# A change to a kernel

A Trainium2 kernel in raw Bass. Each change is traced through the code before it is run; then its result is given, and at the end why.

## The inputs

From the reference program:

~~~python
kernel_name = 'mk_gnn_ffn_d2_gnn_r32_921f54'
~~~

The reference program's inputs, by name, type and shape:

~~~text
x: float32 [3125, 256]
src: int32 [50000]
dst: int32 [50000]
edge_type_8: int32 [50000]
node_type_4: int32 [3125]
L0_gnn_W_qkv: float32 [256, 768]
L0_gnn_b_qkv: float32 [768]
L0_gnn_W_out: float32 [256, 256]
L0_gnn_b_out: float32 [256]
L0_ffn_gamma: float32 [256]
L0_ffn_beta: float32 [256]
L0_ffn_Wr: float32 [256, 8]
L0_ffn_br: float32 [8]
L0_ffn_W1: float32 [8, 256, 512]
L0_ffn_b1: float32 [8, 512]
L0_ffn_W2: float32 [8, 512, 256]
L0_ffn_b2: float32 [8, 256]
L1_gnn_k_linears: float32 [4, 256, 256]
L1_gnn_q_linears: float32 [4, 256, 256]
L1_gnn_v_linears: float32 [4, 256, 256]
L1_gnn_a_linears: float32 [4, 256, 256]
L1_gnn_relation_att: float32 [8, 4, 64, 64]
L1_gnn_relation_msg: float32 [8, 4, 64, 64]
L1_gnn_relation_pri: float32 [8, 4]
L1_gnn_skip: float32 [4]
L1_ffn_W_gat: float32 [256, 16]
L1_ffn_att_src: float32 [4, 4]
L1_ffn_att_dst: float32 [4, 4]
L1_ffn_b_gat: float32 [16]
L1_ffn_ln_gamma: float32 [16]
L1_ffn_ln_beta: float32 [16]
L1_ffn_W1: float32 [4, 256, 512]
L1_ffn_b1: float32 [4, 512]
L1_ffn_W2: float32 [4, 512, 256]
L1_ffn_b2: float32 [4, 256]
L1_ffn_edge_index: int32 [2, 32768]
~~~

## The kernel

This version passes the check below. Parts that the changes do not touch are left out, as marked.

~~~python
from contextlib import ExitStack, contextmanager
import numpy as np
import concourse.bass as bass
from concourse import mybir
P = 128
N, D = 3125, 256
NT = 25
NP = NT * P
GROUP = 5
E0 = 50000
ET = 392
ETP = 400
# ... lines 13 to 15 left out
SP_ = 512
U = 16
Q = 4
S = U // Q
# ... lines 20 to 25 stand in the diff
ALU = mybir.AluOpType
ACT = mybir.ActivationFunctionType
AX = mybir.AxisListType.X
F32, I32, BF = mybir.dt.float32, mybir.dt.int32, mybir.dt.bfloat16
class Chain:
    def __init__(self, eng, sem, start=0, base=None):
        self.eng, self.sem, self.n, self.base = eng, sem, start, base
    def mark(self, ins):
        ins.then_inc(self.sem, 1)
        self.n += 1
    def sync(self):
        self.eng.wait_ge(self.sem, self.n if self.base is None else self.base + self.n)
    def __call__(self, ins):
        self.mark(ins)
        self.sync()
# ... lines 41 to 45 left out
    def sem(self, name):
        self.nsem += 1
        self.sems.append(self.nc.alloc_semaphore(name=f"{name}_{self.nsem}"))
        return self.sems[-1]
    @contextmanager
    def block(self):
        with self.nc.Block() as block:
            yield block
        self.nc.clear_and_free_semaphores(self.sems)
        self.nc.all_engine_barrier()
        self.sems = []
    def sb(self, ctx, name, shape, dt=F32):
        self.nsem += 1
        return ctx.enter_context(self.nc.sbuf_tensor(f"{name}_{self.nsem}", shape, dt))
# ... lines 60 to 64 left out
def bc(ap, shape):
    return ap.to_broadcast(list(shape))
# ... lines 67 to 75 left out
    k.mask_pos = k.sb(ctx, "mask_pos", [P, GT], I32)
    k.glo = k.sb(ctx, "glo", [P, GT])
    k.ghi = k.sb(ctx, "ghi", [P, GT])
    k.mean = k.sb(ctx, "mean", [P, NT])
    k.rstd = k.sb(ctx, "rstd", [P, NT])
    k.stats = k.sb(ctx, "stats", [P, NT, 6])
    k.tmp1 = k.sb(ctx, "tmp1", [P, NT])
    k.tmp2 = k.sb(ctx, "tmp2", [P, NT])
    k.eps = k.sb(ctx, "eps", [P, 1])
# ... lines 85 to 87 left out
    k.v_d = k.dram("v_d", [NP, D])
# ... lines 89 to 94 left out
    k.mask_d = k.dram("mask_d", [NP * NP, 1], BF)
# ... lines 96 to 107 left out
def structure(k):
    nc, io = k.nc, k.io
    with ExitStack() as c:
        rows = k.sb(c, "rows", [100, 3, 4, P], I32)
# ... lines 112 to 126 left out
        nt_i = k.sb(c, "nt_i", [P, NP], I32)
        gd_f = k.sb(c, "gd_f", [P, GT])
        gs_f = k.sb(c, "gs_f", [P, GT])
        lo_i = k.sb(c, "lo_i", [P, GT], I32)
        pc = k.ps(c, "pc")
# ... lines 132 to 137 stand in the diff
            def _(sp):
                for j, name in enumerate(("src_rows", "rel_rows", "dst_rows")):
                    sp.dma_start(rows[:, j, :, :], io[name].rearrange("(p c) e -> p c e", c=4)).then_inc(s_load, 16)
                sp.dma_start(dst0[:, :], io["dst_t"]).then_inc(s_load, 16)
                sp.dma_start(nt_i[:, :], row_bc(io["ntype"], P)).then_inc(s_load, 16)
                sp.dma_start(gsrc[:, :], io["gsrc_t"]).then_inc(s_gload, 16)
                sp.dma_start(gdst[:, :], io["gdst_t"]).then_inc(s_gload, 16)
                sp.dma_start(k.x[:, :, :], io["x"].rearrange("(t p) d -> p t d", p=P)).then_inc(s_gload, 16)
# ... lines 146 to 174 left out
            def _(e):
# ... lines 176 to 184 left out
                e.sem_inc(s_rec, 1)
# ... lines 186 to 190 left out
                e.sem_inc(s_cnt, 1)
# ... lines 192 to 205 left out
                done(e.tensor_tensor(brow[:, :], sidx[0:1, 0:SP_], blk[0:1, 0:SP_], ALU.subtract))
                done(e.tensor_copy(k.step_etile[:, LAG:], brow[:, :]))
                done(e.tensor_tensor(sidx[:, SP_:], sidx[:, SP_:], blk[:, SP_:], ALU.subtract))
# ... lines 209 to 214 stand in the diff
                                                got[:, j, 2 * P:3 * P], ALU.mult, ALU.add))
                e.sem_inc(s_loc, 1)
                for j in range(4):
                    e.wait_ge(s_tr, 2 + j)
                    cols = slice(P * j, P * j + P)
                    done(e.tensor_copy(k.step_src[:, cols], pt[j][:, 0:P]))
# ... lines 221 to 227 stand in the diff
                done(e.tensor_copy(k.glo[:, :], lo_i[:, :]))
                done(e.tensor_copy(gd_f[:, :], gdst[:, 0:GT]))
                done(e.tensor_tensor(k.ghi[:, :], gd_f[:, :], k.glo[:, :], ALU.subtract))
                done(e.tensor_scalar(k.ghi[:, :], k.ghi[:, :], 1.0 / P, None, ALU.mult))
                done(e.tensor_copy(gs_f[:, :], gsrc[:, 0:GT]))
                done(e.scalar_tensor_tensor(k.mask_pos[:, :], gd_f[:, :], float(NP), gs_f[:, :], ALU.mult, ALU.add))
            @block.tensor
            def _(pe):
                pe.wait_ge(s_cnt, 1)
                pe.matmul(pc[:, 0:NT - 1], ones[:, :], low[:, :], start=True, stop=True).then_inc(s_tr, 1)
                pe.wait_ge(s_const, 2)
                pe.wait_ge(s_got, 64)
                for j in range(4):
# ... lines 241 to 258 stand in the diff
            done(e.tensor_scalar(k.mean[:, :], k.mean[:, :], 0.5, None, ALU.mult))
            done(e.tensor_tensor(k.tmp1[:, :], me, mo, ALU.subtract))
# ... lines 261 to 275 stand in the diff
    return 0 if j == 0 else 1
def project0(k, qres):
    nc, io = k.nc, k.io
    with ExitStack() as c:
        w = k.sb(c, "wqkv", [P, 2, 3 * D])
        b = k.sb(c, "bqkv", [P, 3 * D])
        xn = k.sb(c, "xn", [P, GROUP, D])
# ... lines 283 to 291 left out
        with k.block() as block:
            @block.sync
            def _(sp):
                sp.dma_start(w[:, :, :], io["W_qkv"].rearrange("(c p) n -> p c n", p=P)).then_inc(s_w, 16)
                sp.dma_start(b[:, :], row_bc(io["b_qkv"], P)).then_inc(s_w, 16)
                with sp.Fori(0, NT // GROUP) as i:
                    for j in range(GROUP):
                        sp.wait_ge(s_out, i * GROUP + j + 1)
                        for n in range(2):
                            sp.dma_start(dst[n][:, bass.ds(i * GROUP + j, 1), :].rearrange("p a b -> p (a b)"),
                                         stage[:, j, n * D:(n + 1) * D]).then_inc(s_sto[j], 16)
                for j in range(GROUP):
                    sp.wait_ge(s_sto[j], 32 * (NT // GROUP))
            @block.vector
            def _(e):
                e.wait_ge(s_w, 32)
                def norm(i, j, first):
# ... lines 309 to 311 left out
                    e.tensor_scalar(xn[:, j, :], tile_of(k.x, t), k.mean[:, bass.ds(t, 1)],
                                    k.rstd[:, bass.ds(t, 1)], ALU.subtract, ALU.mult).then_inc(s_xn, 1)
                def emit(i, j, first):
# ... lines 315 to 318 left out
                    e.tensor_tensor(tile_of(qres, t), pb[j % 2][:, 0:256], b[:, 0:256], ALU.add).then_inc(s_va, 1)
# ... lines 320 to 331 left out
            def _(a):
                def turn(i, first):
                    for j in range(GROUP):
                        t = i * GROUP + j
                        a.wait_ge(s_tr, t + 1)
                        if not first:
                            a.wait_ge(s_mm, t - GROUP + 1)
                        a.activation(xt[:, j, :, :], pt[j % 2][:, 0:256].rearrange("p (c n) -> p c n", c=2),
                                     ACT.Copy).then_inc(s_xt, 1)
                turn(0, True)
                with a.Fori(1, NT // GROUP) as i:
                    turn(i, False)
# ... lines 344 to 375 left out
def edge_scores(k, score, qres, idx_all, k_d, k_rows, heads):
    nc = k.nc
    TURNS = STEPS // U
    with ExitStack() as c:
# ... lines 380 to 384 left out
        idx = k.sb(c, "idx", [P, S, Q], I32)
# ... lines 386 to 392 left out
            def _(g):
                with g.Fori(0, TURNS) as i:
                    for b in range(S):
                        g.wait_ge(s_idx, i * S + b + 1)
                        g.sem_inc(s_let, 1)
                        for r in range(Q):
                            g.indirect_dma_start(kv[:, b, r, :], None, k_d,
                                                 bass.IndirectOffsetOnAxis(idx[:, b, r:r + 1], 0),
                                                 bounds_check=k_rows - 1, oob_is_err=True).then_inc(s_g[b], 16)
            @block.sync
            def _(sp):
                def fetch(n, b):
                    sp.dma_start(loc[:, b, :], row_bc(k.loc_d.rearrange("s e -> (s e)")[bass.ds(n * (Q * P), Q * P)], P)
                                 ).then_inc(s_l[b], 16)
                for b in range(2):
                    fetch(b, b)
                with sp.Fori(1, STEPS // (2 * Q)) as i:
                    for b in range(2):
                        sp.wait_ge(s_hot, i * 2 + b - 1)
                        fetch(i * 2 + b, b)
            @block.tensor
            def _(pe):
                load = registers(k, pe, k.step_block, NT - 1, "node")
                with pe.Fori(0, TURNS) as i:
                    node = load(i * U + LAG)
                    for j in range(S):
                        n, b = i * S + j, j % 2
                        pe.wait_ge(s_hot, n + 1)
                        pe.wait_ge(s_prod, n + 1)
                        for r in range(Q):
                            ins = pe.matmul(pq[b][:, r * D:(r + 1) * D], hot[:, b, r * P:(r + 1) * P],
                                            tile_of(qres, node[j * Q + r]), start=True, stop=True)
                        ins.then_inc(s_q, 1)
# ... lines 426 to 480 left out
def softmax_numerators(k, score, ex, scale, vv, idx, v_d, v_idx, v_rows):
    nc, io = k.nc, k.io
    L = CG * P
    with ExitStack() as c:
# ... lines 485 to 499 left out
        s_key, s_t, s_st, s_v, s_ends, s_e8, s_m8, s_full = [k.sem(x) for x in
# ... lines 501 to 505 left out
        with k.block() as block:
# ... lines 507 to 543 left out
            def _(g):
                g.wait_ge(s_idx, 1)
                for b in range(S):
                    for r in range(Q):
                        g.indirect_dma_start(vv[:, b, r, :], None, v_d,
                                             bass.IndirectOffsetOnAxis(idx[:, b, r:r + 1], 0),
                                             bounds_check=v_rows - 1, oob_is_err=True).then_inc(s_vv, 16)
# ... lines 551 to 571 left out
            def _(e):
                done = Chain(e, s_v)
                e.tensor_copy(idx[:, :, :], v_idx[:, 0:U].rearrange("p (b r) -> p b r", b=S)).then_inc(s_idx, 1)
# ... lines 575 to 581 left out
                e.sem_inc(s_sc, 1)
# ... lines 583 to 594 left out
                e.sem_inc(s_ends, 1)
                done(e.tensor_scalar(far[:, :], keyf, keyf[:, 0:1], -BIG, ALU.not_equal, ALU.mult))
                done(e.tensor_scalar(key[:, :], keyf, keyf[:, L - 1:L], -BIG, ALU.not_equal, ALU.mult))
# ... lines 598 to 600 left out
                done(e.memset(n8[:, :], -BIG))
                done(e.tensor_tensor(n8[:, 1:2 * CH], k8[:, 1:], k8[:, 0:2 * CH - 1], ALU.not_equal))
                done(e.tensor_scalar(n8[:, 1:2 * CH], n8[:, 1:2 * CH], -BIG, None, ALU.mult))
                segment_max((m8[:, :], k8[:, :]), n8, m8, 2 * CH)
                e.sem_inc(s_m8, 1)
                e.wait_ge(s_full, 32)
                done(e.scalar_tensor_tensor(top[:, :], far[:, :], full[:, 0:1], top[:, :], ALU.add, ALU.max))
# ... lines 608 to 614 stand in the diff
    with ExitStack() as c:
        msg = k.sb(c, "msg", [P, 2, Q, W])
        gap = k.sb(c, "gap", [P, 2, Q, P])
        pick = k.sb(c, "pick", [P, 2, Q, P])
        pm = [k.ps(c, f"pm{i}") for i in range(2 * Q)]
# ... lines 620 to 626 stand in the diff
                    for b in range(S):
                        g.wait_ge(s_idx, i * S + b + 1)
                        g.sem_inc(s_let, 1)
                        for r in range(Q):
                            g.indirect_dma_start(vv[:, b, r, :], None, v_d,
                                                 bass.IndirectOffsetOnAxis(idx[:, b, r:r + 1], 0),
                                                 bounds_check=v_rows - 1, oob_is_err=True).then_inc(s_g[b], 16)
            @block.scalar
            def _(a):
                with a.Fori(0, TURNS) as i:
                    for j in range(S):
                        n, b = i * S + j, j % 2
                        a.wait_ge(s_pick, n + 1)
                        for r in range(Q):
                            ins = a.activation(gap[:, b, r, :], k.iota[:, :], ACT.Abs,
                                               bias=k.step_neg[:, bass.ds(n * Q + r, 1)])
                        ins.then_inc(s_gap, 1)
                        a.wait_ge(s_gap, n + 1)
                        a.wait_ge(s_mm, n + 1)
                        a.activation(pick[:, b, :, :], gap[:, b, :, :], ACT.Relu, scale=-1.0, bias=k.one[:, 0:1]
# ... lines 647 to 652 stand in the diff
                e.sem_inc(s_acc, 1)
                e.sem_inc(s_pick, 2)
                def make(n, j, i, first):
                    b = j % 2
                    e.wait_ge(s_mm, n + 1)
                    w = ex[:, bass.ds(n * Q, Q), :]
# ... lines 659 to 661 left out
                    e.tensor_tensor(msg[:, b, :, 0:D].rearrange("p r (h d) -> p r h d", h=heads),
# ... lines 663 to 665 left out
                def next_indices(n, j):
                    e.wait_ge(s_msg, n + 1)
                    e.tensor_copy(idx[:, j, :], v_idx[:, bass.ds(n * Q + S * Q, Q)]).then_inc(s_idx, 1)
# ... lines 669 to 706 left out
def reciprocal_sums(k, e, s_v, acc, rden):
    done = Chain(e, s_v)
    done(e.tensor_scalar(rden[:, :, :], acc[:, :, D:], 1e-30, None, ALU.max))
    done(e.reciprocal(rden[:, :, :], rden[:, :, :]))
def finish0(k, acc):
    nc, io = k.nc, k.io
    with ExitStack() as c:
# ... lines 714 to 716 left out
        hn = k.sb(c, "hn", [P, GROUP, D])
        xn = k.sb(c, "xn", [P, GROUP, D])
# ... lines 719 to 741 stand in the diff
                    if not first:
                        e.wait_ge(s_tr, t - GROUP + 1)
                        e.wait_ge(s_x, t - GROUP + 1)
                    e.tensor_scalar(xn[:, j, :], tile_of(k.x, t), k.mean[:, bass.ds(t, 1)],
                                    k.rstd[:, bass.ds(t, 1)], ALU.subtract, ALU.mult).then_inc(s_a, 1)
                    e.tensor_tensor(hn[:, j, :].rearrange("p (d h) -> p h d", h=H),
                                    tile_of(acc, t)[:, 0:D].rearrange("p (h d) -> p h d", h=H),
                                    bc(tile_of(rden, t).unsqueeze(2), (P, H, D // H)), ALU.mult).then_inc(s_b, 1)
                    e.wait_ge(s_a, t + 1)
                    e.wait_ge(s_b, t + 1)
                    e.tensor_tensor(hn[:, j, :], hn[:, j, :], xn[:, j, :], ALU.add).then_inc(s_hn, 1)
                def turn(i, first, last):
                    for j in range(GROUP):
# ... lines 755 to 758 left out
                        e.wait_ge(s_hn, t + 1)
# ... lines 760 to 772 stand in the diff
                    for j in range(GROUP):
                        t = i * GROUP + j
                        a.wait_ge(s_tr, t + 1)
                        if not first:
                            a.wait_ge(s_mm, t - GROUP + 1)
                        a.activation(xt[:, j, :, :], pt[j % 2][:, 0:256].rearrange("p (c n) -> p c n", c=2),
                                     ACT.Copy).then_inc(s_xt, 1)
                turn(0, True)
                with a.Fori(1, NT // GROUP) as i:
                    turn(i, False)
            @block.tensor
            def _(pe):
# ... lines 785 to 805 left out
                turn(0, True, False)
# ... lines 807 to 825 stand in the diff
        gb = k.sb(c, "gb", [P, 2, 2])
        xn = k.sb(c, "xn", [P, GROUP, D])
# ... lines 828 to 832 left out
        n_w = 1 + 2 * bool(affine)
        with k.block() as block:
            @block.sync
            def _(sp):
                sp.dma_start(wr[:, :, :], io[w_router].rearrange("(c p) n -> p c n", p=P)).then_inc(s_w, 16)
                if affine:
                    for n, name in enumerate(affine):
                        sp.dma_start(gb[:, n, :], io[name].rearrange("p c -> p c")).then_inc(s_w, 16)
            @block.vector
            def _(e):
# ... lines 843 to 849 stand in the diff
                    e.tensor_copy(xnt[:, :, bass.ds(t * P, P)], xt[:, j, :, :]).then_inc(s_xk, 1)
                def turn(i, first, last):
                    for j in range(GROUP):
# ... lines 853 to 858 left out
                        e.tensor_copy(tile_of(router, t), pr[j % 2][:, 0:R]).then_inc(s_r, 1)
# ... lines 860 to 917 left out
def top2_gates(k, score, gate, E, b_router=None):
    nc, io = k.nc, k.io
    with ExitStack() as c:
# ... lines 921 to 927 left out
        s_b, s_v, s_d, s_e = [k.sem(x) for x in ("b_loaded", "dve", "gap_ready", "exp_ready")]
        wide = lambda a: bc(a[:, :].unsqueeze(2), (P, NT, E))
        iota = bc(k.iota[:, 0:E].unsqueeze(1), (P, NT, E))
        with k.block() as block:
            if b_router:
                @block.sync
                def _(sp):
                    sp.dma_start(b[:, :], row_bc(io[b_router], P)).then_inc(s_b, 16)
            @block.vector
            def _(e):
# ... lines 938 to 951 left out
                done(e.tensor_tensor(m[1][:, :], m[1][:, :], m[0][:, :], ALU.subtract))
                e.sem_inc(s_d, 1)
                e.wait_ge(s_e, 1)
                done(e.tensor_scalar(ww[0][:, :], ww[1][:, :], 1.0, None, ALU.add))
                done(e.reciprocal(ww[0][:, :], ww[0][:, :]))
# ... lines 957 to 960 left out
            @block.scalar
# ... lines 962 to 968 stand in the diff
    @block.gpsimd
    def _(g):
        g.memset(zero1[:, :], 0.0).then_inc(s_z, 1)
        g.wait_ge(s_z, 1)
        def scatter(b):
            g.sem_inc(s_let, 1)
# ... lines 975 to 992 stand in the diff
    FC = F // P
    W1, b1, W2, b2 = "W1_0", "b1_0", "W2_0", "b2_0"
    with ExitStack() as c:
        w1 = k.sb(c, "w1", [P, E, 2, F])
        w2 = k.sb(c, "w2", [P, E, FC, D])
        b1s = k.sb(c, "b1s", [P, E, FC])
        b2s = k.sb(c, "b2s", [P, E, D])
        ht = k.sb(c, "ht", [P, 2, FC, P])
        y = k.sb(c, "y", [P, 2, D])
        ph = [k.ps(c, f"ph{i}") for i in range(2)]
# ... lines 1003 to 1010 stand in the diff
                sp.dma_start(w2[:, :, :, :], io[W2].rearrange("e (c p) d -> p e c d", p=P)).then_inc(s_w, 16)
                sp.dma_start(b1s[:, :, :], io[b1]).then_inc(s_w, 16)
                sp.dma_start(b2s[:, :, :].rearrange("p e d -> p (e d)"),
                             row_bc(io[b2].rearrange("e d -> (e d)"), P)).then_inc(s_w, 16)
            @block.tensor
            def _(pe):
                pe.wait_ge(s_w, 64)
                def hidden(i, n, first):
                    if not first:
                        pe.wait_ge(s_g, i * E + n - 1)
# ... lines 1021 to 1025 left out
                def output(i, n, first):
                    pe.wait_ge(s_g, i * E + n + 1)
                    if not first:
                        pe.wait_ge(s_b, i * E + n - 1)
# ... lines 1030 to 1043 left out
            def _(a):
                a.wait_ge(s_w, 64)
                def turn(i, first):
                    for n in range(E):
                        a.wait_ge(s_h, i * E + n + 1)
                        if not (first and n < 2):
                            a.wait_ge(s_y, i * E + n - 1)
                        for f in range(FC):
                            ins = a.activation(ht[:, n % 2, f, :], ph[n % 2][:, f * P:(f + 1) * P], ACT.Gelu,
                                               bias=b1s[:, n, f:f + 1])
# ... lines 1054 to 1058 left out
            def _(e):
                e.wait_ge(s_w, 64)
                e.sem_inc(s_x, 1)
                with e.Fori(0, NT) as i:
                    for n in range(E):
                        e.wait_ge(s_y, i * E + n + 1)
                        e.tensor_tensor(y[:, n % 2, :], py[n % 2][:, 0:D], b2s[:, n, :], ALU.add).then_inc(s_b, 1)
                        e.wait_ge(s_b, i * E + n + 1)
                        e.wait_ge(s_x, i * E + n + 1)
# ... lines 1068 to 1074 stand in the diff
    with ExitStack() as c:
        w = k.sb(c, "wkvq", [P, 3, T, 2, D])
        rel = k.sb(c, "rel", [P, 2, 2, R, 64])
        pri = k.sb(c, "pri", [P, R, 4])
        xn = k.sb(c, "xn", [P, GROUP, D])
        xm = k.sb(c, "xm", [P, GROUP, T, 2, P])
        kvt = k.sb(c, "kvt", [P, 2, 4, P])
        stage = k.sb(c, "stage", [P, 2, 2, R, D])
# ... lines 1083 to 1086 left out
        s_w, s_blk, s_v, s_xn, s_tr, s_xm, s_kv, s_q, s_kvt, s_qs = [k.sem(x) for x in
# ... lines 1088 to 1092 left out
        with k.block() as block:
# ... lines 1094 to 1126 left out
            def _(e):
# ... lines 1128 to 1135 left out
                e.sem_inc(s_rel, 1)
                def norm(t, j, first):
                    if not first:
                        e.wait_ge(s_tr, t - GROUP + 1)
                    e.tensor_scalar(xn[:, j, :], tile_of(k.x, t), k.mean[:, bass.ds(t, 1)],
                                    k.rstd[:, bass.ds(t, 1)], ALU.subtract, ALU.mult).then_inc(s_xn, 1)
# ... lines 1142 to 1167 left out
            def _(a):
                def turn(i, first):
                    for j in range(GROUP):
# ... lines 1171 to 1176 left out
                        a.activation(tile_of(qres, t), pq[:, 0:D], ACT.Copy).then_inc(s_qs, 1)
# ... lines 1178 to 1232 left out
def finish1(k, acc):
    nc, io = k.nc, k.io
    T = 4
    with ExitStack() as c:
# ... lines 1237 to 1240 left out
        xm = k.sb(c, "xm", [P, GROUP, T, 2, P])
        pt = [k.ps(c, f"pt{i}") for i in range(2)]
# ... lines 1243 to 1248 stand in the diff
                sp.dma_start(w[:, :, :, :], io["a_linears"].rearrange("t (c p) o -> p t c o", p=P)).then_inc(s_w, 16)
                sp.dma_start(skip[:, :], row_bc(io["skip"], P)).then_inc(s_w, 16)
            @block.scalar
            def _(a):
                a.wait_ge(s_w, 32)
                a.activation(skip[:, :], skip[:, :], ACT.Sigmoid).then_inc(s_sig, 1)
            @block.vector
            def _(e):
                done = Chain(e, s_v)
                reciprocal_sums(k, e, k.sem("sums"), acc, rden)
# ... lines 1259 to 1262 left out
                e.sem_inc(s_wr, 1)
# ... lines 1264 to 1270 left out
                def masks(t, j, first):
# ... lines 1272 to 1274 left out
                    for n in range(T):
                        e.scalar_tensor_tensor(
                            xm[:, j, n, :, :], bc(k.ntype[:, bass.ds(t * P, P)].unsqueeze(1), (P, 2, P)), float(n),
                            pt[j % 2][:, 0:2 * P].rearrange("p (c n) -> p c n", c=2), ALU.is_equal,
                            ALU.mult).then_inc(s_xm, 1)
                def turn(i, first, last):
                    for j in range(GROUP):
# ... lines 1282 to 1284 left out
                        if not last or j + 3 < GROUP:
# ... lines 1286 to 1291 stand in the diff
                turn(0, True, False)
# ... lines 1293 to 1299 stand in the diff
                def turned(t, j, first):
# ... lines 1301 to 1307 left out
                def turn(i, first, last):
                    for j in range(GROUP):
# ... lines 1310 to 1313 left out
                        if not first or j >= 2:
                            pe.wait_ge(s_x, t - held(j))
# ... lines 1316 to 1327 left out
def gate_tables(k, h16, gs, gd, rs_all, xnt):
    nc, io = k.nc, k.io
    E, F = 4, 512
    FC = F // P
    B = 8
    with ExitStack() as c:
# ... lines 1334 to 1346 left out
        idx = k.sb(c, "idx", [P, 2, B], I32)
# ... lines 1348 to 1350 left out
        py = [k.ps(c, f"py{i}") for i in range(2)]
        s_w, s_v, s_t, s_tk, s_row, s_all, s_mx, s_cp = [k.sem(x) for x in
# ... lines 1353 to 1361 left out
        rows = k.mask_d.rearrange("(t p f) o -> p t (f o)", p=P, f=NP)
# ... lines 1363 to 1368 left out
        with k.block() as block:
            @block.sync
            def _(sp):
# ... lines 1372 to 1375 left out
                for j in range(2):
                    sp.dma_start(mask[:, j, :], rows[:, j, :]).then_inc(s_m[j], 16)
# ... lines 1378 to 1396 left out
            def _(g):
                g.sem_inc(s_rk, 2)
                g.wait_ge(s_gs, 16)
                g.sem_inc(s_fetch, 1)
                def fetch(n, b, i):
                    g.wait_ge(s_rk, n + 1)
                    g.tensor_copy(idx[:, b, :], k.gpair[:, bass.ds(n * B, B), 1]).then_inc(s_idx, 1)
                    g.wait_ge(s_idx, n + 1)
                    g.sem_inc(s_fetch, 1)
                    for j in range(B):
                        g.indirect_dma_start(rs[:, b, j, :], None, k.gs_d,
                                             bass.IndirectOffsetOnAxis(idx[:, b, j:j + 1], 0),
                                             bounds_check=NP - 1, oob_is_err=True).then_inc(s_rows[b], 16)
                def keep(n, b, turns):
                    g.wait_ge(s_rows[b], turns * (16 * B))
                    g.tensor_copy(rs_all[:, bass.ds(n * B, B), :], rs[:, b, :, :]).then_inc(s_rk, 1)
# ... lines 1413 to 1465 left out
            def _(a):
# ... lines 1467 to 1476 left out
                def gelu(m, b, n):
                    a.wait_ge(s_h, m + 1)
                    a.wait_ge(s_y, m + 1)
                    for f in range(FC):
                        ins = a.activation(ht[:, b, f, :], ph[b][:, f * P:(f + 1) * P], ACT.Gelu,
                                           bias=b1s[:, n, f:f + 1])
# ... lines 1483 to 1537 left out
def gate_sums(k, gs, gd, rs_all, yall, score):
    nc, io = k.nc, k.io
    B = 8
    C = NT * 20
    with ExitStack() as c:
        idx = k.sb(c, "idx", [P, 2, B], I32)
# ... lines 1544 to 1547 left out
        lo = k.sb(c, "lo", [P, 2, B, P])
        hi = k.sb(c, "hi", [P, 2, B, NT])
# ... lines 1550 to 1559 left out
        s_w, s_first, s_idx, s_v, s_e, s_ex, s_hot, s_mm, s_own, s_ownx, s_var, s_std = [k.sem(x) for x in
# ... lines 1561 to 1565 left out
        with k.block() as block:
            @block.sync
            def _(sp):
                for n, name in enumerate(("b_gat", "ln_gamma", "ln_beta")):
                    sp.dma_start(par[:, n, :], row_bc(io[name], P)).then_inc(s_w, 16)
                sp.dma_start(b2s[:, :, :].rearrange("p e d -> p (e d)"),
                             row_bc(io["b2_1"].rearrange("e d -> (e d)"), P)).then_inc(s_w, 16)
                y_from = k.y_d.rearrange("(t p) e d -> p t e d", p=P)
                for j in range(NT // GROUP):
                    ts = slice(j * GROUP, (j + 1) * GROUP)
                    sp.dma_start(yall[:, ts, :, :], y_from[:, ts, :, :]).then_inc(s_yin[j], 16)
# ... lines 1577 to 1594 left out
            def _(a):
                a.wait_ge(s_own, 1)
                a.activation(own[:, :, 0:4], own[:, :, 0:4], ACT.Exp).then_inc(s_ownx, 1)
                with a.Fori(0, GT // (2 * B)) as i:
                    for b in range(2):
                        a.wait_ge(s_e, i * 2 + b + 1)
                        a.activation(f[:, b, :, 0:4], ev[:, b, :, :], ACT.Exp).then_inc(s_ex, 1)
                a.wait_ge(s_var, 1)
                a.activation(v1[:, :], v1[:, :], ACT.Sqrt, bias=k.eps[:, 0:1]).then_inc(s_std, 1)
            @block.tensor
            def _(pe):
                pe.wait_ge(s_first, 1)
                pe.matmul(pa[:, 0:C], zero[:, 0:P], zero[:, :], start=True, stop=False, skip_group_check=True)
                with pe.Fori(0, GT // (2 * B)) as i:
                    for b in range(2):
                        for j in range(B):
                            pe.wait_ge(s_hot, (i * 2 + b) * B + j + 1)
                            pe.matmul(pa[:, 0:C], lo[:, b, j, :], wide[:, j % 4, :], start=False, stop=False,
                                      skip_group_check=True).then_inc(s_mm, 1)
                pe.matmul(pa[:, 0:C], zero[:, 0:P], zero[:, :], start=False, stop=True,
                          skip_group_check=True).then_inc(s_mm, 1)
            @block.vector
            def _(e):
# ... lines 1618 to 1683 left out
                e.wait_ge(s_mm, GT + 2 * B + 1)
# ... lines 1685 to 1697 left out
                e.sem_inc(s_var, 1)
                e.wait_ge(s_std, 1)
# ... lines 1700 to 1705 left out
def combine(k, yall, gate, to):
    E = 4
    s_x, s_o = [k.sem(f"x_ready{g}") for g in range(NT // GROUP)], k.sem("stored")
    s_scaled = k.sem("scaled")
    with k.block() as block:
        @block.vector
        def _(e):
            for t in range(0, 3 * GROUP, GROUP):
                for n in range(E):
                    for j in range(GROUP):
                        if n:
                            e.wait_ge(s_x[t // GROUP], (n - 1) * GROUP + j + 1)
                        e.scalar_tensor_tensor(k.x[:, t + j, :], yall[:, t + j, n, :], gate[:, t + j, n:n + 1],
                                               k.x[:, t + j, :], ALU.mult, ALU.add).then_inc(s_x[t // GROUP], 1)
        @block.scalar
        def _(a):
            for t in range(3 * GROUP, NT, GROUP):
                for n in range(E):
                    for j in range(t, t + GROUP):
                        ins = a.activation(yall[:, j, n, :], yall[:, j, n, :], ACT.Copy, scale=gate[:, j, n:n + 1])
                    ins.then_inc(s_scaled, 1)
        @block.gpsimd
        def _(g):
            for t in range(3 * GROUP, NT, GROUP):
                for n in range(E):
                    g.wait_ge(s_scaled, (t // GROUP - 3) * E + n + 1)
                    if n:
                        g.wait_ge(s_x[t // GROUP], n * GROUP)
                    to = k.x[:, t:t + GROUP, :]
                    g.tensor_tensor(to, to, yall[:, t:t + GROUP, n, :], ALU.add).then_inc(s_x[t // GROUP], GROUP)
        @block.sync
        def _(sp):
            full = to[0:(NT - 1) * P, :].rearrange("(t p) d -> p t d", p=P)
            for t in (GROUP * g for g in (0, 3, 1, 2, 4)):
                sp.wait_ge(s_x[t // GROUP], GROUP * E)
                n = min(t + GROUP, NT - 1)
                sp.dma_start(full[:, t:n, :], k.x[:, t:n, :]).then_inc(s_o, 16)
            sp.dma_start(to[(NT - 1) * P:, :], k.x[0:to.shape[0] - (NT - 1) * P, NT - 1, :]).then_inc(s_o, 16)
            sp.wait_ge(s_o, 16 * (NT // GROUP + 1))
# ... lines 1745 to 1749 left out
        def _(sp):
            sp.dma_start(to[0:(NT - 1) * P, :].rearrange("(t p) d -> p t d", p=P), k.x[:, 0:NT - 1, :]).then_inc(s_o, 16)
            sp.dma_start(to[(NT - 1) * P:, :], k.x[0:to.shape[0] - (NT - 1) * P, NT - 1, :]).then_inc(s_o, 16)
            sp.wait_ge(s_o, 32)
# ... lines 1754 to 1775 left out
        mix1(k, dumps[3] if dumps else out)
def attention(k, layer):
# ... lines 1778 to 1784 stand in the diff
        (project0, project1)[layer](k, qres)
        ex = k.sb(c, "ex", [P, SP_, H])
        vv = k.sb(c, "vv", [P, S, Q, D])
        idx = k.sb(c, "idx", [P, S, Q], I32)
        with ExitStack() as c2:
# ... lines 1790 to 1809 stand in the diff
    with ExitStack() as c:
        gate = k.sb(c, "gate", [P, NT, 4])
        score = k.sb(c, "score", [P, NT, 4])
# ... lines 1813 to 1823 stand in the diff
        top2_gates(k, score, gate, 4)
# ... lines 1825 to 1879 left out
~~~

## The check

Each version is built for the chip and then run in the instruction-level simulator with its race detector on. The run must end, and the outputs must be finite and agree with the reference within bounds. A version can fail by a data race, a semaphore race, a deadlock, NaN or inf, wrong values, a read of memory that it has not written, or a refusal by the build. The simulator fills memory that was never written with NaN and refuses most reads of bytes that still belong to an earlier tile.

## Change 1, to the kernel above

~~~diff
--- before.py
+++ after.py
@@ -20,6 +20,7 @@
 LAG = 8
 GE = 32768
 GT = GE // P
+EARLY_MARKS = 16
 H = 8
 BIG = 1.0e30
 LN_EPS = 1e-5
@@ -132,6 +133,7 @@
         pt = [k.ps(c, f"pt{i}") for i in range(4)]
         s_load, s_gload, s_const, s_v, s_cnt, s_rec, s_recd = [k.sem(x) for x in
             ("loaded", "gate_loaded", "const_done", "dve", "counts_summed", "rec_ready", "rec_stored")]
+        s_bn = k.sem("statistics")
         s_step, s_got, s_tr, s_loc, s_locd = [k.sem(x) for x in ("steps_ready", "got", "turned", "loc_ready", "loc_stored")]
         with k.block() as block:
             @block.sync
@@ -209,6 +211,11 @@
                 done(e.tensor_scalar(sidx[:, SP_:], sidx[:, SP_:], float(ETP - 1), None, ALU.min))
                 done(e.tensor_copy(k.step_tile[:, :], sidx[:, SP_:]))
                 e.sem_inc(s_step, 1)
+                e.wait_ge(s_gload, 16 * 3)
+                with e.Fori(0, NT // GROUP) as i:
+                    for j in range(GROUP):
+                        row_stats(k, e, i * GROUP + j, s_bn)
+                e.wait_ge(s_bn, NT)
                 e.wait_ge(s_got, 64)
                 for j in range(4):
                     done(e.scalar_tensor_tensor(locr[:, j, :], bc(blk[:, SP_ + j:SP_ + j + 1], (P, P)), -float(P),
@@ -221,7 +228,6 @@
                     done(e.tensor_copy(k.step_rel[:, cols], pt[j][:, P:2 * P]))
                     done(e.scalar_tensor_tensor(k.step_neg[:, cols], blk[:, cols], float(P), pt[j][:, 2 * P:3 * P],
                                                 ALU.mult, ALU.subtract))
-                e.wait_ge(s_gload, 16 * 3)
                 done(e.tensor_copy(k.gpair[:, :, 0], gdst[:, :]))
                 done(e.tensor_copy(k.gpair[:, :, 1], gsrc[:, :]))
                 done(e.tensor_scalar(lo_i[:, :], gdst[:, 0:GT], P - 1, None, ALU.bitwise_and))
@@ -241,18 +247,15 @@
                     for r in range(3):
                         ins = pe.transpose(pt[j][:, r * P:(r + 1) * P], got[:, j, r * P:(r + 1) * P], k.ident[:, :])
                     ins.then_inc(s_tr, 1)
-def ln_stats(k, x):
+def row_stats(k, e, t, done):
+    e.bn_stats(k.stats[:, bass.ds(t, 1), :].rearrange("p a b -> p (a b)"), tile_of(k.x, t)).then_inc(done, 1)
+def ln_scales(k, twice=False):
     nc = k.nc
     s_v, s_var, s_std = k.sem("ln_dve"), k.sem("ln_var"), k.sem("ln_std")
     with k.block() as block:
         @block.vector
         def _(e):
-            with e.Fori(0, NT // GROUP) as i:
-                for j in range(GROUP):
-                    e.bn_stats(k.stats[:, bass.ds(i * GROUP + j, 1), :].rearrange("p a b -> p (a b)"),
-                               x[:, bass.ds(i * GROUP + j, 1), :].rearrange("p a b -> p (a b)")).then_inc(s_v, 1)
-            done = Chain(e, s_v, start=NT)
-            done.sync()
+            done = Chain(e, s_v)
             me, mo = k.stats[:, :, 1], k.stats[:, :, 4]
             ve, vo = k.stats[:, :, 2], k.stats[:, :, 5]
             done(e.tensor_tensor(k.mean[:, :], me, mo, ALU.add))
@@ -261,15 +264,22 @@
             done(e.tensor_tensor(k.tmp1[:, :], k.tmp1[:, :], k.tmp1[:, :], ALU.mult))
             done(e.tensor_tensor(k.tmp2[:, :], ve, vo, ALU.add))
             done(e.tensor_scalar(k.tmp2[:, :], k.tmp2[:, :], 1.0 / D, None, ALU.mult))
-            e.scalar_tensor_tensor(k.tmp1[:, :], k.tmp1[:, :], 0.25, k.tmp2[:, :], ALU.mult,
-                                   ALU.add).then_inc(s_var, 1)
+            done(e.scalar_tensor_tensor(k.tmp1[:, :], k.tmp1[:, :], 0.25, k.tmp2[:, :], ALU.mult, ALU.add))
+            e.sem_inc(s_var, 1)
             e.wait_ge(s_std, 1)
-            e.reciprocal(k.rstd[:, :], k.tmp2[:, :]).then_inc(s_var, 1)
-            e.wait_ge(s_var, 2)
+            done(e.reciprocal(k.rstd[:, :], k.tmp2[:, :]))
+            if twice:
+                done(e.tensor_tensor(k.tmp1[:, :], k.tmp1[:, :], k.rstd[:, :], ALU.mult))
+                done(e.tensor_tensor(k.tmp1[:, :], k.tmp1[:, :], k.rstd[:, :], ALU.mult))
+                e.sem_inc(s_var, 1)
+                e.wait_ge(s_std, 2)
+                done(e.reciprocal(k.tmp2[:, :], k.tmp2[:, :]))
+                done(e.tensor_tensor(k.rstd[:, :], k.rstd[:, :], k.tmp2[:, :], ALU.mult))
         @block.scalar
         def _(a):
-            a.wait_ge(s_var, 1)
-            a.activation(k.tmp2[:, :], k.tmp1[:, :], ACT.Sqrt, bias=k.eps[:, 0:1]).then_inc(s_std, 1)
+            for n in range(1 + twice):
+                a.wait_ge(s_var, n + 1)
+                a.activation(k.tmp2[:, :], k.tmp1[:, :], ACT.Sqrt, bias=k.eps[:, 0:1]).then_inc(s_std, 1)
 def tile_of(t3, t, n=1):
     return t3[:, bass.ds(t, n), :].rearrange("p a b -> p (a b)")
 def held(j):
@@ -608,7 +618,7 @@
                 done(e.scalar_tensor_tensor(top[:, :], key[:, :], full[:, 1:2], top[:, :], ALU.add, ALU.max))
                 e.tensor_tensor(top[:, :], st2, top[:, :], ALU.subtract).then_inc(s_dif, 1)
                 e.wait_ge(s_bk, 8)
-def edge_messages(k, ex, acc, vv, idx, v_d, v_idx, v_rows, heads):
+def edge_messages(k, ex, acc, vv, idx, v_d, v_idx, v_rows, heads, clear):
     nc = k.nc
     W = D + H
     TURNS = STEPS // U
@@ -620,7 +630,19 @@
         s_gap, s_first, s_idx, s_msg, s_exc, s_pick, s_mm, s_acc, s_let = [k.sem(x) for x in
             ("gap_ready", "msg_first", "idx_ready", "msg_ready", "ex_ready", "pick_ready", "summed", "added", "fetch_let")]
         s_g = [k.sem(f"rows_in{b}") for b in range(S)]
+        neg = k.sb(c, "neg", [P, NP // 4], BF)
+        s_neg, s_cleared = k.sem("neg_ready"), k.sem("mask_cleared")
         with k.block() as block:
+            if clear:
+                @block.sync
+                def _(sp):
+                    sp.wait_ge(s_neg, 1)
+                    fill = k.mask_d.rearrange("(t p n f) o -> t p n (f o)", p=P, n=4, f=NP // 4)
+                    for t in range(NT):
+                        if t:
+                            sp.wait_ge(s_cleared, 16 * t)
+                        sp.dma_start(fill[t], bc(neg[:, :].unsqueeze(1), (P, 4, NP // 4))).then_inc(s_cleared, 16)
+                    sp.wait_ge(s_cleared, 16 * NT)
             @block.gpsimd
             def _(g):
                 with g.Fori(0, TURNS - 1) as i:
@@ -647,6 +669,7 @@
                                      ).then_inc(s_pick, 1)
             @block.vector
             def _(e):
+                e.memset(neg[:, :], -BIG).then_inc(s_neg, 1)
                 e.memset(acc[:, :, :], 0.0).then_inc(s_first, 1)
                 e.wait_ge(s_first, 1)
                 e.sem_inc(s_mm, 2)
@@ -719,23 +742,17 @@
         xt = k.sb(c, "xt", [P, GROUP, 2, P])
         pt = [k.ps(c, f"pt{i}") for i in range(2)]
         py = [k.ps(c, f"py{i}") for i in range(2)]
-        neg = k.sb(c, "neg", [P, NP // 4], BF)
-        s_neg, s_cleared = k.sem("neg_ready"), k.sem("mask_cleared")
         s_w, s_v, s_a, s_b, s_hn, s_tr, s_xt, s_mm, s_y, s_x = [k.sem(x) for x in
             ("w_loaded", "dve", "normed", "scaled", "h_ready", "turned", "xt_ready", "product", "biased", "x_ready")]
+        s_bn = k.sem("statistics")
         with k.block() as block:
+            mark_mask(k, block, c, 0, EARLY_MARKS)
             @block.sync
             def _(sp):
                 sp.dma_start(w[:, :, :], io["W_out"].rearrange("(c p) n -> p c n", p=P)).then_inc(s_w, 16)
                 sp.dma_start(b[:, :], row_bc(io["b_out"], P)).then_inc(s_w, 16)
-                sp.wait_ge(s_neg, 1)
-                clear = k.mask_d.rearrange("(t p n f) o -> t p n (f o)", p=P, n=4, f=NP // 4)
-                for t in range(NT):
-                    sp.dma_start(clear[t], bc(neg[:, :].unsqueeze(1), (P, 4, NP // 4))).then_inc(s_cleared, 16)
-                sp.wait_ge(s_cleared, 16 * NT)
             @block.vector
             def _(e):
-                e.memset(neg[:, :], -BIG).then_inc(s_neg, 1)
                 e.wait_ge(s_w, 32)
                 reciprocal_sums(k, e, s_v, acc, rden)
                 def scaled(t, j, first):
@@ -760,13 +777,15 @@
                         e.tensor_tensor(xn[:, j, :], py[j % 2][:, 0:D], b[:, :], ALU.add).then_inc(s_y, 1)
                         e.wait_ge(s_y, t + 1)
                         e.tensor_tensor(tile_of(k.x, t), tile_of(k.x, t), xn[:, j, :], ALU.add).then_inc(s_x, 1)
+                        e.wait_ge(s_x, t + 1)
+                        row_stats(k, e, t, s_bn)
                 for j in range(3):
                     scaled(j, j, True)
                 turn(0, True, False)
                 with e.Fori(1, NT // GROUP - 1) as i:
                     turn(i, False, False)
                 turn(NT // GROUP - 1, False, True)
-                e.wait_ge(s_x, NT)
+                e.wait_ge(s_bn, NT)
             @block.scalar
             def _(a):
                 def turn(i, first):
@@ -807,19 +826,7 @@
                 with pe.Fori(1, NT // GROUP - 1) as i:
                     turn(i, False, False)
                 turn(NT // GROUP - 1, False, True)
-def normalize(k, x, out):
-    nc = k.nc
-    s_v = k.sem("normed")
-    with k.block() as block:
-        @block.vector
-        def _(e):
-            with e.Fori(0, NT // GROUP) as i:
-                for j in range(GROUP):
-                    t = i * GROUP + j
-                    e.tensor_scalar(tile_of(out, t), tile_of(x, t), k.mean[:, bass.ds(t, 1)],
-                                    k.rstd[:, bass.ds(t, 1)], ALU.subtract, ALU.mult).then_inc(s_v, 1)
-            e.wait_ge(s_v, NT)
-def columns(k, x, xnt, router, w_router, R, affine):
+def columns(k, xnt, router, w_router, R, affine):
     nc, io = k.nc, k.io
     with ExitStack() as c:
         wr = k.sb(c, "wr", [P, 2, R])
@@ -843,7 +850,7 @@
                 def norm(t, j, first):
                     if not first:
                         e.wait_ge(s_tr, t - GROUP + 1)
-                    e.tensor_scalar(xn[:, j, :], tile_of(x, t), k.mean[:, bass.ds(t, 1)],
+                    e.tensor_scalar(xn[:, j, :], tile_of(k.x, t), k.mean[:, bass.ds(t, 1)],
                                     k.rstd[:, bass.ds(t, 1)], ALU.subtract, ALU.mult).then_inc(s_xn, 1)
                 def keep(t, j):
                     e.wait_ge(s_xt, t + 1)
@@ -962,7 +969,7 @@
             def _(a):
                 a.wait_ge(s_d, 1)
                 a.activation(ww[1][:, :], m[1][:, :], ACT.Exp).then_inc(s_e, 1)
-def mark_mask(k, block, c):
+def mark_mask(k, block, c, lo, hi):
     idx = k.sb(c, "idx", [P, 2], I32)
     zero1 = k.sb(c, "zero1", [P, 1], BF)
     s_i, s_mark, s_let, s_z = [k.sem(x) for x in ("pos_ready", "marked", "scatter_let", "zero_ready")]
@@ -975,18 +982,18 @@
             g.indirect_dma_start(k.mask_d, bass.IndirectOffsetOnAxis(idx[:, b:b + 1], 0), zero1[:, :], None,
                                  bounds_check=NP * NP - 1, oob_is_err=True).then_inc(s_mark, 16)
         for b in range(2):
-            g.tensor_copy(idx[:, b:b + 1], k.mask_pos[:, b:b + 1]).then_inc(s_i, 1)
+            g.tensor_copy(idx[:, b:b + 1], k.mask_pos[:, lo + b:lo + b + 1]).then_inc(s_i, 1)
         g.wait_ge(s_i, 2)
         scatter(0)
-        with g.Fori(0, GT // 2 - 1) as i:
+        with g.Fori(0, (hi - lo) // 2 - 1) as i:
             for b in range(2):
                 g.wait_ge(s_mark, i * 32 + 16 * b + 16)
                 scatter(1 - b)
-                g.tensor_copy(idx[:, b:b + 1], k.mask_pos[:, bass.ds(i * 2 + b + 2, 1)]).then_inc(s_i, 1)
+                g.tensor_copy(idx[:, b:b + 1], k.mask_pos[:, bass.ds(i * 2 + (lo + b + 2), 1)]).then_inc(s_i, 1)
                 g.wait_ge(s_i, i * 2 + b + 3)
-        g.wait_ge(s_mark, 16 * (GT - 1))
+        g.wait_ge(s_mark, 16 * (hi - lo - 1))
         scatter(1)
-        g.wait_ge(s_mark, 16 * GT)
+        g.wait_ge(s_mark, 16 * (hi - lo))
 def experts(k, xnt, gate, E):
     nc, io = k.nc, k.io
     F = 512
@@ -1003,8 +1010,9 @@
         py = [k.ps(c, f"py{i}") for i in range(2)]
         s_w, s_h, s_g, s_y, s_b, s_x = [k.sem(x) for x in
             ("w_loaded", "hidden", "gelu_ready", "product", "biased", "x_ready")]
+        s_bn = k.sem("statistics")
         with k.block() as block:
-            mark_mask(k, block, c)
+            mark_mask(k, block, c, EARLY_MARKS, GT)
             @block.sync
             def _(sp):
                 sp.dma_start(w1[:, :, :, :], io[W1].rearrange("e (c p) f -> p e c f", p=P)).then_inc(s_w, 16)
@@ -1068,7 +1076,9 @@
                         e.scalar_tensor_tensor(tile_of(k.x, i), y[:, n % 2, :],
                                                tile_of(gate, i)[:, n:n + 1], tile_of(k.x, i),
                                                ALU.mult, ALU.add).then_inc(s_x, 1)
-                e.wait_ge(s_x, NT * E + 1)
+                    e.wait_ge(s_x, i * E + (E + 1))
+                    row_stats(k, e, i, s_bn)
+                e.wait_ge(s_bn, NT)
 def project1(k, qres):
     nc, io = k.nc, k.io
     T, R = 4, 8
@@ -1243,6 +1253,7 @@
         py = [k.ps(c, f"py{i}") for i in range(2)]
         s_w, s_v, s_sig, s_wr, s_hn, s_tr, s_xm, s_mm, s_x = [k.sem(x) for x in
             ("w_loaded", "dve", "sigmoid", "w_ready", "h_ready", "turned", "masked", "product", "x_ready")]
+        s_bn = k.sem("statistics")
         with k.block() as block:
             @block.sync
             def _(sp):
@@ -1286,6 +1297,8 @@
                             scaled(t + 3, (j + 3) % GROUP, first and j + 3 < GROUP)
                         e.wait_ge(s_mm, t + 1)
                         e.tensor_tensor(tile_of(k.x, t), tile_of(k.x, t), py[j % 2][:, 0:D], ALU.add).then_inc(s_x, 1)
+                        e.wait_ge(s_x, t + 1)
+                        row_stats(k, e, t, s_bn)
                 for j in range(3):
                     scaled(j, j, True)
                 masks(0, 0, True)
@@ -1293,7 +1306,7 @@
                 with e.Fori(1, NT // GROUP - 1) as i:
                     turn(i, False, False)
                 turn(NT // GROUP - 1, False, True)
-                e.wait_ge(s_x, NT)
+                e.wait_ge(s_bn, NT)
             @block.tensor
             def _(pe):
                 pe.wait_ge(s_wr, 1)
@@ -1778,7 +1791,7 @@
     heads, rows, scale = ((8, NP, 32 ** -0.5), (4, NP * 8, 1.0))[layer]
     k_d, v_d = ((k.k_d, k.v_d), (k.kr_d, k.vr_d))[layer]
     steps = (k.step_src, k.step_rel)[layer]
-    ln_stats(k, k.x)
+    ln_scales(k)
     with ExitStack() as c:
         acc = k.sb(c, "acc", [P, NT, D + H])
         qres = acc[:, :, 0:D]
@@ -1790,20 +1803,16 @@
             score = k.sb(c2, "score", [P, ETP, H])
             edge_scores(k, score, qres, steps, k_d, rows, heads)
             softmax_numerators(k, score, ex, scale, vv, idx, v_d, steps, rows)
-        edge_messages(k, ex, acc, vv, idx, v_d, steps, rows, heads)
+        edge_messages(k, ex, acc, vv, idx, v_d, steps, rows, heads, clear=layer == 0)
         (finish0, finish1)[layer](k, acc)
 def mix0(k):
     with ExitStack() as c:
         gate = k.sb(c, "gate", [P, NT, 8])
-        ln_stats(k, k.x)
+        ln_scales(k, twice=True)
         xnt = k.sb(c, "xnt", [P, 2, NP])
         with ExitStack() as c2:
             router = k.sb(c2, "router", [P, NT, 8])
-            with ExitStack() as c3:
-                xn = k.sb(c3, "xn", [P, NT, D])
-                normalize(k, k.x, xn)
-                ln_stats(k, xn)
-                columns(k, xn, xnt, router, "Wr", 8, ("gamma", "beta"))
+            columns(k, xnt, router, "Wr", 8, ("gamma", "beta"))
             top2_gates(k, router, gate, 8, "br")
         experts(k, xnt, gate, 8)
 def mix1(k, out):
@@ -1813,11 +1822,11 @@
         gs = k.sb(c, "gs", [P, NT, 20])
         gd = k.sb(c, "gd", [P, NT, 8])
         rs_all = k.sb(c, "rs_all", [P, GT, 20])
-        ln_stats(k, k.x)
+        ln_scales(k)
         with ExitStack() as c2:
             xnt = k.sb(c2, "xnt", [P, 2, NP])
             router = k.sb(c2, "router", [P, NT, 16])
-            columns(k, k.x, xnt, router, "W_gat", 16, None)
+            columns(k, xnt, router, "W_gat", 16, None)
             gate_tables(k, router, gs, gd, rs_all, xnt)
         yall = k.sb(c, "yall", [P, NT, 4, D])
         gate_sums(k, gs, gd, rs_all, yall, score)
~~~

### Trace

1. The hunks in order.
 - `EARLY_MARKS = 16` is a new constant.
 - `structure`: new semaphore `s_bn`. The wait on `s_gload` moves up, followed by a `Fori` of 25 `row_stats` (reads `k.x`, writes `k.stats`).
 - `ln_stats` becomes `ln_scales`: no `bn_stats`, a `done` on each vector step, and an optional second pass over `tmp1`, `tmp2` and `rstd`.
 - `edge_messages`: `neg` (800 bf16), `s_neg`, `s_cleared`, and a sync program clearing `k.mask_d` when `clear`.
 - `finish0`: the clear is gone; `mark_mask(…, 0, 16)` is added, with `row_stats` per tile.
 - `normalize` is removed, and `columns` reads `k.x`.
 - `mark_mask` takes `lo, hi`. `experts` marks 16 to 256 and adds `row_stats`; `finish1` adds `row_stats`.
 - Callers: `ln_scales`, `clear=layer == 0`, `twice=True` in `mix0`, and no full-size `xn`.

2. `structure`. Could `bn_stats` read `k.x` before it has landed? Three DMAs increment `s_gload` by 16 each: `gsrc`, `gdst` and `k.x`. Only when all have landed is 48 reached, and `e.wait_ge(s_gload, 16 * 3)` asks for 48. The Trainium skill's DMA page warns that a partial count on a shared semaphore says nothing about one transfer; 48 is the full sum, so the warning does not bite. The later reads of `gdst` and `gsrc` still follow this wait.

3. Could the moved wait close a cycle? The vector program has passed `e.sem_inc(s_step, 1)` before it. The sync program issues the `s_gload` DMAs straight after the `s_load` ones in the printed lines, with no wait between them. The tensor program waits on `s_cnt`, `s_const` and `s_got`; none of these is first raised by vector after the new loop in the printed lines. The loop runs i=0..4, j=0..4, t=0..24, so `s_bn` ends at 25, and `e.wait_ge(s_bn, NT)` asks for 25. No cycle.

4. Who writes `k.stats` before each `ln_scales`? `attention(0)` takes it from `structure`, `mix0` from `finish0`, `attention(1)` from `experts`, and `mix1` from `finish1`. Each producer is the last writer of `k.x` before its consumer, and each has a wait for `s_bn` at 25 inside its block, ahead of the barrier. The order of the top-level calls lies in lines left out, but the function names fix the pairing.

5. `ln_scales`, single pass. The chain starts at 0 and each `done` waits for its own count. `tmp1` receives the variance and is waited for, then `e.sem_inc(s_var, 1)` is issued. The increment is a sequencer instruction, but it follows a completed wait, so it cannot fire early. Scalar waits for 1 and writes `tmp2`; vector waits for `s_std` 1 and takes the reciprocal into `rstd`. All is ordered.

6. `twice=True`. After `rstd = r1`, two waited multiplies give `tmp1 = var * r1 * r1`. Scalar's second trip waits for `s_var` 2 and overwrites `tmp2`. Is vector's read of the old `tmp2` finished? That read is the first reciprocal, closed by its `done` before the second `sem_inc`. Vector then waits for `s_std` 2, inverts `tmp2` in place and multiplies it into `rstd`.

7. Are the values equal to the removed path? Before, `xn = (x - mean) * r1` had mean 0 up to rounding and variance `var * r1²`; the second normalisation multiplied by `1/sqrt(var*r1² + eps)`. Now `columns` computes `(x - mean) * r1 * r2`, the same expression apart from rounding. For a row with zero variance r1 is about 316 and r2 about 316, a product near 1e5, finite, multiplied by a difference of about 0. Values hold.

8. `edge_messages`, clearing. Size: 25 · 128 · 4 · 800 = 10,240,000 = 3200², the whole of `mask_d`. The source has a zero step on its middle dim, and a source may repeat. Sync waits for `s_neg` 1 from the memset, then for 16·t before DMA t (16 at t=1, 192 at t=12, 384 at t=24), and finally for 400. Only one DMA is in flight at a time, and `neg` outlives them all. Neither printed gather uses `mask_d`; they read `v_d`. Lines 669 to 706 are left out, so whether another sync program stands there cannot be seen; none of the printed names belongs to one.

9. Layer 1: `neg` is still written, and `s_neg` has no waiter. Could the clear at block end overtake that increment? The next vector instruction is `e.memset(acc…)` with `s_first`, which is waited for. The PSUM page calls the VectorE queue strict FIFO, and the VectorE page says the next operation starts only after the earlier pipeline drains. The neg memset, being earlier on that queue, has finished when `s_first` reaches 1, well before the barrier. The extra 1600 bytes per partition replace nothing large here; `score` (12,800 bytes) was freed with `c2`.

10. `mark_mask(0, 16)` in `finish0`. `idx` columns 0 and 1 receive positions 0 and 1; `scatter(0)` sends 0. `Fori(0, 7)`: i=0, b=0 waits for 16, sends position 1, copies position 2 into column 0, and waits for `s_i` 3. i=0, b=1 waits for 32, sends 2, and copies 3. Middle, i=3, b=0: waits for 112, sends 7, copies 8, waits for `s_i` 9. Last, i=6, b=1: waits for 224, sends 14, copies 12+0+1+2 = 15. Then wait 240, send 15, wait 256: sixteen scatters.

11. `mark_mask(16, 256)` in `experts`: 240 columns, `Fori(0, 119)`. The last copy is 236 + (16+1+2) = 255, then waits for 3824 and 3840. Columns 0..255 are covered once across the two calls. Each scatter waits for the previous one's full increment, and repeated positions all write 0.

12. Could a mark land before the clear? The clear ends with its wait for 400 inside `edge_messages`, and `k.block` runs a barrier before `finish0` starts. `k.mask_pos` was written in `structure`. Do `finish0`'s own programs clash with the added gpsimd one? The visible ones are sync, vector, scalar and tensor; its gpsimd slot is otherwise unused in the printed lines. The removed `s_neg` and `s_cleared` waits left together with their increments.

13. `finish0` statistics. `s_x` gains 1 per tile, so after tile t it is t+1, and `e.wait_ge(s_x, t + 1)` precedes the read. In the first turn t is a Python integer; `tile_of` already takes `bass.ds(t, 1)` with such values. `scaled(t+3)` reads `k.x` tile t+3, `k.mean` and `k.rstd`, none of which `row_stats` writes. Final: `s_bn` 25.

14. `experts` statistics. `s_x` starts at 1 and gains 8 per tile: after i=0 it is 9 = 0·8+9, after i=12 it is 105, after i=24 it is 201. The wait `i * E + (E + 1)` gives 9, 105 and 201. `finish1` has the same form as `finish0`; the tensor wait on `s_x` only lags behind it.

15. `columns`: both callers dropped the argument, `norm` reads `k.x`, and `mix0` needs 25,600 bytes less. All three visible callers of the old `ln_stats` are converted.

16. Weighing: no printed line opens a race, a cycle or a wrong index. The riskiest new access is the early scatter into `mask_d` after the moved clear, closed by `sp.wait_ge(s_cleared, 16 * NT)` and the block barrier. The next is the folded double normalisation, closed by the algebra of step 7. A pass is forecast, with the left-out lines as the remaining doubt.

Verdict before the run: it passes the check (chance of passing: 90 in 100).

### Result

The version passed the check.

## Why change 1 passed

A near version failed with a semaphore race:

~~~text
SemaphoreRace: SP (I-2174) waits for semaphore $114 mask_cleared_179 >= 16, which can be met by SP (I-2171) (incremented it to 16) and also by SP (I-2172) (incremented it to 32): on hardware the wait may pass after either.
~~~

From that version to this one:

~~~diff
--- before.py
+++ after.py
@@ -640,6 +640,6 @@
                     fill = k.mask_d.rearrange("(t p n f) o -> t p n (f o)", p=P, n=4, f=NP // 4)
                     for t in range(NT):
-                        if t >= 2:
-                            sp.wait_ge(s_cleared, 16 * (t - 1))
+                        if t:
+                            sp.wait_ge(s_cleared, 16 * t)
                         sp.dma_start(fill[t], bc(neg[:, :].unsqueeze(1), (P, 4, NP // 4))).then_inc(s_cleared, 16)
                     sp.wait_ge(s_cleared, 16 * NT)
~~~

The easiest place to break is the moved clear of `k.mask_d`. Its 25 DMAs all increment `s_cleared` by 16. The printed loop waits `sp.wait_ge(s_cleared, 16 * t)` before DMA t for every t from 1. At t=1 only the first DMA has been issued, so only it can bring the count to 16. At t=24 the wait is for 384, the sum of all 24 issued. The last wait, 400, is again the full sum.

In the near version the guard was `if t >= 2` with `16 * (t - 1)`. Before t=2 two DMAs were in flight and the wait asked for 16. The message names that wait, met by SP (I-2171) or by SP (I-2172). The rule comes from the message, and the DMA page of the Trainium skill gives the same warning for two transfers in flight on one semaphore. The deleted clear in `finish0` issued all 25 with no wait between them and only `16 * NT` at the end, so no wait there was ambiguous.

The near version's final wait also covered everything, and its destinations `fill[t]` are disjoint with a constant source. Damage to data on a chip from that race is therefore unlikely (not run). The final wait inside `edge_messages`, with the block's end, orders the clear before the scatters of `finish0`.

The trace in hindsight. The forecast was right. Step 8 decided it: it counted 16·t before DMA t and one clearing DMA in flight. It did not say that a looser count would let two DMAs meet one wait, and step 16 ranked the scatter after the clear as the riskiest access instead.

Step 9 is false in "the next operation starts only after the earlier pipeline drains": the VectorE page adds that a next operation that is not held starts earlier. Step 8 is false in "Neither printed gather": `edge_messages` prints one `indirect_dma_start`, on `v_d`.

Steps 3, 4, 8 and 12 rested partly on left-out lines, and the pass settles those doubts for the simulator only.

To carry over. When a run of DMAs on one semaphore is paced by waits inside the loop, check that each wait asks for the full sum of every DMA issued so far, or that each DMA it does not count is ordered after those it counts; otherwise a smaller count can be met by a later DMA.
